# A change to a kernel

A Trainium2 kernel in raw Bass. Each change is traced through the code before it is run; then its result is given, and at the end why.

## The inputs

The reference program's inputs, by name, type and shape:

~~~text
x: float32 [4, 512, 512]
ctx_2048: float32 [4, 512, 512]
mask_1x1xSxS2_fc1: float32 [1, 1, 512, 512]
mask_Bx1xSxS2_ff1: float32 [4, 1, 512, 512]
L0_xattn_ln1_s: float32 [512]
L0_xattn_ln1_b: float32 [512]
L0_xattn_w_qkv: float32 [512, 1536]
L0_xattn_b_qkv: float32 [1536]
L0_xattn_w_ao: float32 [512, 512]
L0_xattn_b_ao: float32 [512]
L0_xattn_ln2_s: float32 [512]
L0_xattn_ln2_b: float32 [512]
L0_xattn_w_q: float32 [512, 512]
L0_xattn_b_q: float32 [512]
L0_xattn_w_kv: float32 [512, 1024]
L0_xattn_b_kv: float32 [1024]
L0_xattn_w_co: float32 [512, 512]
L0_xattn_b_co: float32 [512]
L0_xattn_ln3_s: float32 [512]
L0_xattn_ln3_b: float32 [512]
L0_xattn_w1: float32 [512, 2048]
L0_xattn_b1: float32 [2048]
L0_xattn_w2: float32 [2048, 512]
L0_xattn_b2: float32 [512]
L1_xattn_w_q: float32 [512, 512]
L1_xattn_w_k: float32 [512, 512]
L1_xattn_w_v: float32 [512, 512]
L1_xattn_w_o: float32 [512, 512]
L1_xattn_alpha: float32 []
~~~

## The kernel

This version passes the check below. Parts that the changes do not touch are left out, as marked.

~~~python
from contextlib import ExitStack
import concourse.bass as bass
from concourse import mybir
F32 = mybir.dt.float32
F32R = mybir.dt.float32r
ALU = mybir.AluOpType
ACT = mybir.ActivationFunctionType
P = 128
B, S, H = 4, 512, 512
NH, HD = 16, 32
T = S // P
C = H // P
FF = 4 * H
M = FF // P
GH = P // HD
G = NH // GH
TILES = NH * T
EPS = 1e-5
HI, LO = 0, 1
PASSES = ((HI, HI), (LO, HI), (HI, LO))
def wait(eng, sem, value):
    if not isinstance(value, int) or value > 0:
        eng.wait_ge(sem, value)
def hold(dve, sem, value, cell):
    wait(dve, sem, value)
    dve.memset(cell, 0.0)
def over_batch(eng, step):
    step(0)
    with eng.Fori(1, B) as b:
        step(b)
class Place:
    def __init__(self, nc, ctx, phase):
        self.nc, self.ctx, self.phase, self.sems = nc, ctx, phase, []
    def sb(self, name, shape, dt=F32):
        return self.ctx.enter_context(self.nc.sbuf_tensor(f"{self.phase}_{name}", shape, dt))
    def sem(self, name):
        self.sems.append(self.ctx.enter_context(self.nc.semaphore(f"{self.phase}_{name}")))
        return self.sems[-1]
    def clear_sems(self):
        with self.nc.Block() as block:
            @block.sync
            def _(sp):
                for s in self.sems:
                    sp.sem_clear(s)
def chunks(w):
    return w.rearrange("(c p) n -> p c n", p=P)
def tiles(x, b):
    return x[b, :, :].rearrange("(t p) n -> p t n", p=P)
def row(v, n):
    return v.rearrange("(a n) -> a n", a=1).broadcast_to([P, n])
def project_phase(nc, name, ps, ident, x, norm, transposed, natural, scratch):
    blocks = [w for w, _, _ in transposed] + [w for w, _ in natural]
    nb, nt = len(blocks), len(transposed)
    outs = nb * G
    with ExitStack() as ctx, ExitStack() as work:
        pl = Place(nc, ctx, name)
        staged = pl.sb("staged", [P, nb, C, H])
        w = pl.sb("w", [P, nb, 2, C, H], F32R)
        xt = pl.sb("xt", [P, T, H])
        xh = pl.sb("xh", [P, T, H]) if norm else xt
        stats = pl.sb("stats", [P, T, 6])
        mv = pl.sb("mv", [P, T, 2])
# ... lines 63 to 69 left out
        xT = pl.sb("xT", [P, 2, C, S], F32R)
        bcol = pl.sb("bcol", [P, max(nt, 1), G])
        brow = pl.sb("brow", [P, H])
        out = pl.sb("out", [P, 4, 2, S], F32R)
# ... lines 74 to 88 left out
        stored = [pl.sem(f"stored{i}") for i in range(4)]
        turn_bank = lambda n: ps[:, n % 2, :]
        made_bank = lambda n: ps[:, 4 + n % 4, :]
        block = work.enter_context(nc.Block())
        @block.sync
        def _(sp):
            loads = [(staged[:, i], chunks(blocks[i])) for i in range(nb)]
            loads += [(bcol[:, i, :], bias) for i, (_, bias, _) in enumerate(transposed)]
            loads += [(brow[:], row(bias, H)) for _, bias in natural]
            if norm:
                loads += [(ln_s[:], norm[0]), (ln_b[:], norm[1])]
            sp.dma_start(xt[:], tiles(x, 0)).then_inc(x_in, 16)
            for to, src in loads:
                sp.dma_start(to, src).then_inc(w_in, 16)
            def step(b):
                if not isinstance(b, int):
                    if norm:
                        wait(sp, normed, b * T)
                    else:
                        wait(sp, turned, b * C)
                    sp.dma_start(xt[:], tiles(x, b)).then_inc(x_in, 16)
                for n in range(outs):
                    wait(sp, ready, b * outs + n + 1)
                    blk, g = divmod(n, G)
                    if blk < nt:
                        to = scratch["heads"][transposed[blk][2], b, g, :, :, :]
                        sp.dma_start(to.rearrange("k p n -> p k n"), out[:, n % 4].bitcast(F32))\
                          .then_inc(stored[n % 4], 16)
                    else:
                        sp.dma_start(scratch["v"][b, :, g, :], out[:, n % 4, 0, :].bitcast(F32))\
                          .then_inc(stored[n % 4], 16)
            over_batch(sp, step)
            for s in stored:
                sp.wait_ge(s, 16 * B * outs // 4)
        @block.scalar
        def _(act):
            n_in = 16 * (nb + nt + len(natural) + (2 if norm else 0))
            act.wait_ge(w_in, n_in)
            for i in range(nb):
                act.activation(w[:, i, HI], staged[:, i], ACT.Copy).then_inc(w_hi, 1)
            act.wait_ge(eps_set, 1)
            def step(b):
                if norm:
                    act.wait_ge(stat, b * (2 * T + 1) + 2 * T)
                    act.activation(std[:], mv[:, :, 1], ACT.Sqrt, bias=eps[:, 0:1]).then_inc(std_done, 1)
                for c in range(C):
                    n = b * C + c
                    wait(act, cut, n - 1)
                    act.wait_ge(turned, n + 1)
                    if norm:
                        act.activation(full[:, c % 2], turn_bank(c), ACT.Identity, bias=ln_b[:, c:c + 1],
                                       scale=ln_s[:, c:c + 1]).then_inc(full_done, 1)
                    else:
                        act.activation(full[:, c % 2], turn_bank(c), ACT.Copy).then_inc(full_done, 1)
                for n in range(nt * G):
                    blk, g = divmod(n, G)
                    use = b * (outs // 4) + n // 4
                    wait(act, stored[n % 4], 16 * use)
                    act.wait_ge(made, b * outs + n + 1)
                    act.activation(out[:, n % 4, HI], made_bank(n), ACT.Identity, bias=bcol[:, blk, g:g + 1])\
                       .then_inc(rounded, 1)
            over_batch(act, step)
        @block.vector
        def _(dve):
            dve.memset(eps[:], EPS).then_inc(eps_set, 1)
            dve.wait_ge(w_in, 16 * (nb + nt + len(natural) + (2 if norm else 0)))
            for i in range(nb):
                dve.wait_ge(w_hi, i + 1)
                dve.tensor_tensor(w[:, i, LO], staged[:, i], w[:, i, HI].bitcast(F32), ALU.subtract)\
                   .then_inc(w_lo, 1)
            def step(b):
                dve.wait_ge(x_in, 16 * b + 16)
                if norm:
                    done = b * (2 * T + 1)
                    for t in range(T):
                        dve.bn_stats(stats[:, t, :], xt[:, t, :]).then_inc(stat, 1)
                    hold(dve, stat, done + T, held[:, 0:1])
                    for t in range(T):
                        dve.bn_aggr(mv[:, t, :], stats[:, t, :]).then_inc(stat, 1)
                    dve.wait_ge(std_done, b + 1)
                    dve.reciprocal(rstd[:], std[:]).then_inc(stat, 1)
                    dve.wait_ge(stat, done + 2 * T + 1)
                    wait(dve, turned, b * C)
                    for t in range(T):
                        dve.tensor_scalar(xh[:, t, :], xt[:, t, :], mv[:, t, 0:1], rstd[:, t:t + 1],
                                          ALU.subtract, ALU.mult).then_inc(normed, 1)
                wait(dve, made, b * outs)
                for c in range(C):
                    n = b * C + c
                    dve.wait_ge(full_done, n + 1)
                    dve.tensor_copy(xT[:, HI, c], full[:, c % 2]).then_inc(hi_done, 1)
                    dve.wait_ge(hi_done, n + 1)
                    dve.tensor_tensor(xT[:, LO, c], full[:, c % 2], xT[:, HI, c].bitcast(F32), ALU.subtract)\
                       .then_inc(cut, 1)
                for n in range(outs):
                    blk, g = divmod(n, G)
                    use = b * (outs // 4) + n // 4
                    if blk < nt:
                        dve.wait_ge(rounded, b * nt * G + n + 1)
                        dve.scalar_tensor_tensor(out[:, n % 4, LO], made_bank(n), bcol[:, blk, g:g + 1],
                                                 out[:, n % 4, HI].bitcast(F32), ALU.add, ALU.subtract)\
                           .then_inc(ready, 1)
                    else:
                        wait(dve, stored[n % 4], 16 * use)
                        dve.wait_ge(made, b * outs + n + 1)
                        dve.tensor_tensor(out[:, n % 4, 0].bitcast(F32), made_bank(n), brow[:], ALU.add)\
                           .then_inc(ready, 1)
            over_batch(dve, step)
        @block.tensor
        def _(pe):
            def step(b):
                for c in range(C):
                    n = b * C + c
                    wait(pe, full_done, n - 1)
                    if c == 0:
                        if norm:
                            pe.wait_ge(normed, b * T + T)
                        else:
                            pe.wait_ge(x_in, 16 * b + 16)
                    for t in range(T):
                        mm = pe.transpose(turn_bank(c)[:, t * P:(t + 1) * P], xh[:, t, c * P:(c + 1) * P], ident[:])
                    mm.then_inc(turned, 1)
                pe.wait_ge(cut, b * C + C)
                pe.wait_ge(w_lo, nb)
                for n in range(outs):
                    blk, g = divmod(n, G)
                    wait(pe, ready, b * outs + n - 3)
                    k = 0
                    for c in range(C):
                        for a, m in PASSES:
                            part = slice(g * P, (g + 1) * P)
                            if blk < nt:
                                lhsT, rhs = w[:, blk, a, c, part], xT[:, m, c, :]
                            else:
                                lhsT, rhs = xT[:, a, c, part], w[:, blk, m, c, :]
                            mm = pe.matmul(made_bank(n), lhsT, rhs, start=(k == 0), stop=(k == 3 * C - 1))
                            k += 1
                    mm.then_inc(made, 1)
            over_batch(pe, step)
        work.close()
        pl.clear_sems()
def attention_phase(nc, name, ps, ident, scratch, q_slot, k_slot, mask, w_o, b_o, x, x_out):
    per_seq_mask = mask.shape[0] == B
    SLOTS = 8
    RING = 8
    ADD_LAG = 2
    LAG = 4
    TAKE_LAG = LAG - 1
    with ExitStack() as ctx, ExitStack() as work:
        pl = Place(nc, ctx, name)
        qs = pl.sb("qs", [3 * HD, SLOTS, S], F32R)
        ks = pl.sb("ks", [3 * HD, SLOTS, S], F32R)
        v = pl.sb("v", [P, T, H])
        msk = pl.sb("msk", [P, T, S])
        away = pl.sb("away", [P, T, S])
        tile = pl.sb("tile", [P, RING, S])
        least = pl.sb("least", [P, RING])
        held = pl.sb("held", [P, 2])
        rowsum = pl.sb("rowsum", [P, 2, GH, T])
        inv = pl.sb("inv", [P, GH, T])
        spread = pl.sb("spread", [P, T, GH, HD])
        ones = pl.sb("ones", [P, GH, HD])
        scale = pl.sb("scale", [P, S])
        pT = pl.sb("pT", [P, 2, GH, T, S])
        cn = pl.sb("cn", [P, S])
        cT = pl.sb("cT", [P, 2, G, S], F32R)
        w = pl.sb("w", [P, 2, C, H], F32R)
        xt = pl.sb("xt", [P, T, H])
        brow = pl.sb("brow", [P, H])
        xo = pl.sb("xo", [P, 2, H])
        staged = pT[:, 0, :, 0, :]
        w_in, w_hi, w_lo = pl.sem("w_in"), pl.sem("w_hi"), pl.sem("w_lo")
        head_in = [pl.sem(f"head_in{i}") for i in range(SLOTS)]
        v_in, mask_in, x_in = pl.sem("v_in"), pl.sem("mask_in"), pl.sem("x_in")
        away_done = pl.sem("away_done")
        scores = pl.sem("scores")
        masked = pl.sem("masked")
        added = pl.sem("added")
        probs = pl.sem("probs")
        turned = pl.sem("turned")
        taken = pl.sem("taken")
        ones_set = pl.sem("ones_set")
        inv_done = pl.sem("inv_done")
        spread_done = pl.sem("spread_done")
        scale_turned = pl.sem("scale_turned")
        scale_done = pl.sem("scale_done")
        ctx_made = pl.sem("ctx_made")
        ctx_done = pl.sem("ctx_done")
        ctx_hi, ctx_lo = pl.sem("ctx_hi"), pl.sem("ctx_lo")
        with_bias = pl.sem("with_bias")
        out_made = pl.sem("out_made")
        out_ready = pl.sem("out_ready")
        stored = [pl.sem(f"stored{i}") for i in range(2)]
        score_bank = lambda i: ps[:, i % 2, :]
        turn_bank = lambda i: ps[:, 2 + i % 2, :]
        out_bank = lambda i: ps[:, 4 + i % 2, :]
        ctx_bank = ps[:, 6, :]
        scale_bank = ps[:, 7, :]
        block = work.enter_context(nc.Block())
        def over_sequences(eng, step, late):
            step(0, None)
            with eng.Fori(1, B) as b:
                step(b, b - 1)
            for i in range(TILES):
                late(B - 1, i)
        PV_AT = LAG + 3
        @block.sync
        def _(sp):
            sp.dma_start(staged, chunks(w_o)).then_inc(w_in, 16)
            sp.dma_start(brow[:], row(b_o, H)).then_inc(w_in, 16)
            if not per_seq_mask:
                sp.dma_start(msk[:], tiles(mask[:, 0], 0)).then_inc(mask_in, 16)
            def store(b):
                for t in range(T):
                    wait(sp, out_ready, b * T + t + 1)
                    sp.dma_start(x_out[b, t * P:(t + 1) * P, :], xo[:, t % 2, :]).then_inc(stored[t % 2], 16)
            def late(b, i):
                if i == 32:
                    store(b)
            def step(b, before):
                if per_seq_mask:
                    wait(sp, masked, b * TILES)
                    wait(sp, away_done, b)
                    sp.dma_start(msk[:], tiles(mask[:, 0], b)).then_inc(mask_in, 16)
                for h in range(NH):
                    g, j = divmod(h, GH)
                    s, mine = h % SLOTS, slice(j * HD, (j + 1) * HD)
                    wait(sp, scores, b * TILES + (h - SLOTS + 1) * T)
                    q, k = (scratch["heads"][n, b, g, :, mine, :] for n in (q_slot, k_slot))
                    sp.dma_start(qs[0:2 * HD, s].bitcast(F32), q)\
                      .then_inc(head_in[s], 16)
                    sp.dma_start(qs[2 * HD:3 * HD, s].bitcast(F32), q[HI]).then_inc(head_in[s], 16)
                    sp.dma_start(ks[0:HD, s].bitcast(F32), k[HI]).then_inc(head_in[s], 16)
                    sp.dma_start(ks[HD:3 * HD, s].bitcast(F32), k).then_inc(head_in[s], 16)
                    if h == 4:
                        wait(sp, ctx_made, b * G)
                        sp.dma_start(v[:], scratch["v"][b, :, :, :]).then_inc(v_in, 16)
                    if before is not None and h == 8:
                        late(before, 32)
                    if h == 9:
                        wait(sp, out_ready, b * T)
                        sp.dma_start(xt[:], tiles(x, b)).then_inc(x_in, 16)
            over_sequences(sp, step, late)
            for s in stored:
                sp.wait_ge(s, 16 * B * T // 2)
        @block.gpsimd
        def _(pool):
            def spread_group(b, g):
                wait(pool, inv_done, b * G + g + 1)
                wait(pool, scale_turned, b * G + g)
                for t in range(T):
                    pool.tensor_tensor(spread[:, t], inv[:, :, t:t + 1].broadcast_to([P, GH, HD]), ones[:],
                                       ALU.mult).then_inc(spread_done, 1)
            def rest_of_group(b, g):
                wait(pool, ctx_hi, b * G + g + 1)
                pool.tensor_tensor(cT[:, LO, g], cn[:], cT[:, HI, g].bitcast(F32), ALU.subtract).then_inc(ctx_lo, 1)
            def late(b, i):
                if i == 4:
                    spread_group(b, G - 1)
                if i == 8:
                    rest_of_group(b, G - 1)
            def step(b, before):
                if before is not None:
                    late(before, 4)
                    late(before, 8)
                for g in range(G - 1):
                    spread_group(b, g)
                    rest_of_group(b, g)
                wait(pool, x_in, 16 * b + 16)
                for t in range(T):
                    pool.tensor_tensor(xt[:, t, :], xt[:, t, :], brow[:], ALU.add).then_inc(with_bias, 1)
            pool.memset(ones[:], 1.0).then_inc(ones_set, 1)
            pool.wait_ge(ones_set, 1)
            pool.wait_ge(w_in, 32)
            over_sequences(pool, step, late)
        @block.scalar
        def _(act):
            def end_group(b, g, i):
                if i == 8:
                    wait(act, scale_turned, b * G + g + 1)
                    wait(act, ctx_done, b * G + g)
                    act.activation(scale[:], scale_bank, ACT.Copy).then_inc(scale_done, 1)
                if i == 11:
                    wait(act, ctx_done, b * G + g + 1)
                    if g == 0:
                        wait(act, out_made, b * T)
                    act.activation(cT[:, HI, g], cn[:], ACT.Copy).then_inc(ctx_hi, 1)
            def take(b, n):
                h, t = divmod(n, T)
                g, j = divmod(h, GH)
                if n % (GH * T) == 0:
                    wait(act, ctx_made, b * G + g - 1)
                act.wait_ge(turned, b * TILES + n + 1)
                act.activation(pT[:, g % 2, j, :, t * P:(t + 1) * P],
                               turn_bank(n).rearrange("p (k q) -> p k q", k=T), ACT.Copy).then_inc(taken, 1)
            def late(b, i):
                if i < TAKE_LAG:
                    take(b, TILES - TAKE_LAG + i)
                if i < GH * T:
                    end_group(b, G - 1, i)
            def step(b, before):
                for i in range(TILES):
                    h, t = divmod(i, T)
                    g, j = divmod(h, GH)
                    if t == 0 and j == 0:
                        wait(act, inv_done, b * G + g - 1)
                    act.wait_ge(added, b * TILES + i + 1)
                    act.activation(tile[:, i % RING], tile[:, i % RING], ACT.Exp, scale=-1.0,
                                   bias=least[:, i % RING:i % RING + 1],
                                   accum_out=rowsum[:, g % 2, j, t:t + 1]).then_inc(probs, 1)
                    if before is not None:
                        late(before, i)
                    if i >= TAKE_LAG:
                        take(b, i - TAKE_LAG)
                    if g > 0:
                        end_group(b, g - 1, i % (GH * T))
            act.wait_ge(w_in, 32)
            act.activation(w[:, HI], staged, ACT.Copy).then_inc(w_hi, 1)
            act.wait_ge(w_lo, 1)
            over_sequences(act, step, late)
        @block.vector
        def _(dve):
            def add(b, n):
                t = n % T
                dve.tensor_tensor_reduce(out=tile[:, n % RING], in0=tile[:, n % RING], in1=away[:, t, :],
                                         scale=1.0, scalar=3.0e38, op0=ALU.add, op1=ALU.min,
                                         accum_out=least[:, n % RING:n % RING + 1]).then_inc(added, 1)
            def end_group(b, g, i):
                if i == 4:
                    wait(dve, probs, b * TILES + (g + 1) * GH * T)
                    wait(dve, spread_done, (b * G + g) * T)
                    dve.reciprocal(inv[:], rowsum[:, g % 2]).then_inc(inv_done, 1)
                if i == 10:
                    wait(dve, scale_done, b * G + g + 1)
                    wait(dve, ctx_made, b * G + g + 1)
                    wait(dve, ctx_lo, b * G + g)
                    dve.tensor_tensor(cn[:], ctx_bank, scale[:], ALU.mult).then_inc(ctx_done, 1)
            def out_tile(b, t):
                wait(dve, with_bias, b * T + t + 1)
                wait(dve, stored[t % 2], 16 * (b * (T // 2) + t // 2))
                wait(dve, out_made, b * T + t + 1)
                dve.tensor_tensor(xo[:, t % 2], out_bank(t), xt[:, t, :], ALU.add).then_inc(out_ready, 1)
            def late(b, i):
                if i < GH * T:
                    end_group(b, G - 1, i)
                if i in (16, 20, 24, 28):
                    out_tile(b, (i - 16) // 4)
            def last_adds(b):
                hold(dve, masked, b * TILES + TILES, held[:, 0:1])
                add(b, TILES - 2)
                add(b, TILES - 1)
            def make_away(b):
                wait(dve, added, b * TILES)
                dve.wait_ge(mask_in, 16 * b + 16)
                dve.tensor_scalar(away[:], msk[:], -10000.0, 10000.0, ALU.mult, ALU.add).then_inc(away_done, 1)
                hold(dve, away_done, b + 1, held[:, 1:2])
            def step(b, before):
                if per_seq_mask or before is None:
                    if before is not None:
                        last_adds(before)
                    make_away(b)
                for i in range(TILES):
                    wait(dve, turned, b * TILES + i - RING + 1)
                    wait(dve, scores, b * TILES + i + 1)
                    wait(dve, masked, b * TILES + i - ADD_LAG + 1)
                    dve.scalar_tensor_tensor(tile[:, i % RING], score_bank(i), -float(HD) ** -0.5, msk[:, i % T, :],
                                             ALU.mult, ALU.mult).then_inc(masked, 1)
                    if i >= ADD_LAG:
                        add(b, i - ADD_LAG)
                    elif before is not None and not per_seq_mask:
                        add(before, TILES + i - ADD_LAG)
                    if before is not None:
                        late(before, i)
                    if i >= GH * T:
                        end_group(b, i // (GH * T) - 1, i % (GH * T))
            dve.wait_ge(w_hi, 1)
            dve.tensor_tensor(w[:, LO], staged, w[:, HI].bitcast(F32), ALU.subtract).then_inc(w_lo, 1)
            step(0, None)
            with dve.Fori(1, B) as b:
                step(b, b - 1)
            last_adds(B - 1)
            for i in range(TILES):
                late(B - 1, i)
        @block.tensor
        def _(pe):
            def turn(b, n):
                wait(pe, taken, b * TILES + n - 1)
                wait(pe, probs, b * TILES + n + 1)
                for k in range(T):
                    mm = pe.transpose(turn_bank(n)[:, k * P:(k + 1) * P], tile[:, n % RING, k * P:(k + 1) * P], ident[:])
                mm.then_inc(turned, 1)
            def end_group(b, g, i):
                if i == 7:
                    wait(pe, spread_done, (b * G + g + 1) * T)
                    wait(pe, scale_done, b * G + g)
                    for t in range(T):
                        mm = pe.transpose(scale_bank[:, t * P:(t + 1) * P],
                                          spread[:, t].rearrange("p j d -> p (j d)"), ident[:])
                    mm.then_inc(scale_turned, 1)
                if i == PV_AT:
                    if g == 0:
                        wait(pe, v_in, 16 * b + 16)
                    wait(pe, ctx_done, b * G + g)
                    wait(pe, taken, b * TILES + (g + 1) * GH * T)
                    for k in range(T):
                        for j in range(GH):
                            h = g * GH + j
                            mm = pe.matmul(ctx_bank[j * HD:(j + 1) * HD, :], v[:, k, h * HD:(h + 1) * HD],
                                           pT[:, g % 2, j, k, :], start=(k == 0), stop=(k == T - 1))
                    mm.then_inc(ctx_made, 1)
            def out_tile(b, t):
                wait(pe, ctx_lo, b * G + G)
                wait(pe, out_ready, b * T + max(t - 1, 0))
                n = 0
                for c in range(C):
                    for a, m in PASSES:
                        mm = pe.matmul(out_bank(t), cT[:, a, c, t * P:(t + 1) * P], w[:, m, c, :],
                                       start=(n == 0), stop=(n == 3 * C - 1))
                        n += 1
                mm.then_inc(out_made, 1)
            def late(b, i):
                if i < LAG:
                    turn(b, TILES - LAG + i)
                if i < GH * T:
                    end_group(b, G - 1, i)
                if i in (15, 19, 23, 27):
                    out_tile(b, (i - 15) // 4)
            def step(b, before):
                for i in range(TILES):
                    h, t = divmod(i, T)
                    s = h % SLOTS
                    if t == 0:
                        use = b * (NH // SLOTS) + h // SLOTS + 1
                        pe.wait_ge(head_in[s], 64 * use)
                    wait(pe, masked, b * TILES + i - 1)
                    pe.matmul(score_bank(i), qs[:, s, t * P:(t + 1) * P], ks[:, s, :], start=True, stop=True)\
                      .then_inc(scores, 1)
                    if before is not None:
                        late(before, i)
                    if i >= LAG:
                        turn(b, i - LAG)
                    if i >= GH * T:
                        end_group(b, i // (GH * T) - 1, i % (GH * T))
            over_sequences(pe, step, late)
        work.close()
        pl.clear_sems()
def mlp_phase(nc, name, ps, ident, x, norm, w1, b1, w2, b2, x_out):
    with ExitStack() as ctx, ExitStack() as work:
        pl = Place(nc, ctx, name)
        w1s = pl.sb("w1s", [P, 2, C, FF], F32R)
        w2s = pl.sb("w2s", [P, 2, M, H], F32R)
        staged = pl.sb("staged", [P, 2, FF])
        xt = pl.sb("xt", [P, T, H])
        stats = pl.sb("stats", [P, T, 6])
        mv = pl.sb("mv", [P, T, 2])
        std = pl.sb("std", [P, T])
        rstd = pl.sb("rstd", [P, T])
        eps = pl.sb("eps", [P, 1])
        held = pl.sb("held", [P, 1])
        ln_s = pl.sb("ln_s", [P, C])
        ln_b = pl.sb("ln_b", [P, C])
        b1c = pl.sb("b1c", [P, M])
        brow = pl.sb("brow", [P, H])
        xT = pl.sb("xT", [P, 2, C, S], F32R)
        gel = pl.sb("gel", [P, 2, S])
        hT = pl.sb("hT", [P, 2, 2, S], F32R)
        xo = pl.sb("xo", [P, 2, H])
        xh = staged[:, 0].rearrange("p (t n) -> p t n", t=T)
        full = staged[:, 1, 0:2 * S].rearrange("p (a n) -> p a n", a=2)
# ... lines 558 to 567 left out
        with_bias = pl.sem("with_bias")
        out_ready = pl.sem("out_ready")
        stored = [pl.sem(f"stored{i}") for i in range(2)]
        turn_bank = lambda n: ps[:, n % 2, :]
        hid_bank = lambda n: ps[:, 2 + n % 2, :]
        out_bank = lambda t: ps[:, 4 + t, :]
        PIECES = 2 * C
        w1_piece = lambda n, part: w1s[:, part, n, :]
        w2_piece = lambda n, part: w2s[:, part, (n - C) * T:(n - C + 1) * T, :].rearrange("p m n -> p (m n)")
        piece = lambda n, part: w1_piece(n, part) if n < C else w2_piece(n, part)
        block = work.enter_context(nc.Block())
        @block.sync
        def _(sp):
            for n in range(PIECES):
                wait(sp, w_lo, n - 1)
                if n < C:
                    src = w1[n * P:(n + 1) * P, :]
                    to = staged[:, n % 2]
                else:
                    src = w2[(n - C) * FF // C:(n - C + 1) * FF // C, :].rearrange("(m p) n -> p m n", p=P)
                    to = staged[:, n % 2].rearrange("p (m n) -> p m n", n=H)
                sp.dma_start(to, src).then_inc(staged_in[n % 2], 16)
                if n == 0:
                    for to, src in ((ln_s[:], norm[0]), (ln_b[:], norm[1]),
                                    (b1c[:], b1), (brow[:], row(b2, H))):
                        sp.dma_start(to, src).then_inc(par_in, 16)
            def step(b):
                wait(sp, out_ready, b * T)
                sp.dma_start(xt[:], tiles(x, b)).then_inc(x_in, 16)
                for t in range(T):
                    sp.wait_ge(out_ready, b * T + t + 1)
                    sp.dma_start(x_out[b, t * P:(t + 1) * P, :], xo[:, t % 2, :]).then_inc(stored[t % 2], 16)
            over_batch(sp, step)
            for s in stored:
                sp.wait_ge(s, 16 * B * T // 2)
        @block.gpsimd
        def _(pool):
            def step(b):
                pool.wait_ge(normed, b * T + T)
                for t in range(T):
                    pool.tensor_tensor(xt[:, t, :], xt[:, t, :], brow[:], ALU.add).then_inc(with_bias, 1)
            pool.wait_ge(par_in, 64)
            over_batch(pool, step)
        @block.scalar
        def _(act):
            act.wait_ge(par_in, 64)
            act.wait_ge(eps_set, 1)
            for n in range(PIECES):
                act.wait_ge(staged_in[n % 2], 16 * (n // 2 + 1))
                act.activation(piece(n, HI), staged[:, n % 2], ACT.Copy).then_inc(w_hi, 1)
            act.wait_ge(w_lo, PIECES)
            def step(b):
                act.wait_ge(stat, b * (2 * T + 1) + 2 * T)
                act.activation(std[:], mv[:, :, 1], ACT.Sqrt, bias=eps[:, 0:1]).then_inc(std_done, 1)
                for c in range(C):
                    n = b * C + c
                    wait(act, cut, n - 1)
                    act.wait_ge(turned, n + 1)
                    act.activation(full[:, c % 2], turn_bank(c), ACT.Identity, bias=ln_b[:, c:c + 1],
                                   scale=ln_s[:, c:c + 1]).then_inc(full_done, 1)
                for m in range(M):
                    n = b * M + m
                    wait(act, gel_cut, n - 1)
                    act.wait_ge(hid_made, n + 1)
                    act.activation(gel[:, m % 2], hid_bank(m), ACT.Gelu_apprx_tanh, bias=b1c[:, m:m + 1])\
                       .then_inc(gel_done, 1)
            over_batch(act, step)
        @block.vector
        def _(dve):
            dve.memset(eps[:], EPS).then_inc(eps_set, 1)
            for n in range(PIECES):
                dve.wait_ge(w_hi, n + 1)
                dve.tensor_tensor(piece(n, LO), staged[:, n % 2], piece(n, HI).bitcast(F32), ALU.subtract)\
                   .then_inc(w_lo, 1)
            dve.wait_ge(w_lo, PIECES)
            def step(b):
                done = b * (2 * T + 1)
                dve.wait_ge(x_in, 16 * b + 16)
                for t in range(T):
                    dve.bn_stats(stats[:, t, :], xt[:, t, :]).then_inc(stat, 1)
                hold(dve, stat, done + T, held[:, 0:1])
                for t in range(T):
                    dve.bn_aggr(mv[:, t, :], stats[:, t, :]).then_inc(stat, 1)
                dve.wait_ge(std_done, b + 1)
                dve.reciprocal(rstd[:], std[:]).then_inc(stat, 1)
                dve.wait_ge(stat, done + 2 * T + 1)
                wait(dve, turned, b * C)
                for t in range(T):
                    dve.tensor_scalar(xh[:, t, :], xt[:, t, :], mv[:, t, 0:1], rstd[:, t:t + 1],
                                      ALU.subtract, ALU.mult).then_inc(normed, 1)
                wait(dve, hid_made, b * M)
                for c in range(C):
                    n = b * C + c
                    dve.wait_ge(full_done, n + 1)
                    dve.tensor_copy(xT[:, HI, c], full[:, c % 2]).then_inc(hi_done, 1)
                    dve.wait_ge(hi_done, n + 1)
                    dve.tensor_tensor(xT[:, LO, c], full[:, c % 2], xT[:, HI, c].bitcast(F32), ALU.subtract)\
                       .then_inc(cut, 1)
                for m in range(M):
                    n = b * M + m
                    wait(dve, hid_used, n - 1)
                    dve.wait_ge(gel_done, n + 1)
                    dve.tensor_copy(hT[:, m % 2, HI], gel[:, m % 2]).then_inc(gel_hi, 1)
                    dve.wait_ge(gel_hi, n + 1)
                    dve.tensor_tensor(hT[:, m % 2, LO], gel[:, m % 2], hT[:, m % 2, HI].bitcast(F32), ALU.subtract)\
                       .then_inc(gel_cut, 1)
                dve.wait_ge(with_bias, b * T + T)
                dve.wait_ge(hid_used, b * M + M)
                for t in range(T):
                    wait(dve, stored[t % 2], 16 * (b * (T // 2) + t // 2))
                    dve.tensor_tensor(xo[:, t % 2], out_bank(t), xt[:, t, :], ALU.add).then_inc(out_ready, 1)
            over_batch(dve, step)
        @block.tensor
        def _(pe):
            pe.wait_ge(w_lo, PIECES)
            def step(b):
                pe.wait_ge(normed, b * T + T)
                for c in range(C):
                    wait(pe, full_done, b * C + c - 1)
                    for t in range(T):
                        mm = pe.transpose(turn_bank(c)[:, t * P:(t + 1) * P], xh[:, t, c * P:(c + 1) * P], ident[:])
                    mm.then_inc(turned, 1)
                pe.wait_ge(cut, b * C + C)
                for m in range(M + 2):
                    if m < M:
                        wait(pe, gel_done, b * M + m - 1)
                        n = 0
                        for c in range(C):
                            for a, r in PASSES:
                                mm = pe.matmul(hid_bank(m), w1s[:, a, c, m * P:(m + 1) * P], xT[:, r, c, :],
                                               start=(n == 0), stop=(n == 3 * C - 1))
                                n += 1
                        mm.then_inc(hid_made, 1)
                    k = m - 2
                    if k >= 0:
                        if k == 0:
                            wait(pe, out_ready, b * T)
                        pe.wait_ge(gel_cut, b * M + k + 1)
                        for t in range(T):
                            for n, (a, r) in enumerate(PASSES):
                                mm = pe.matmul(out_bank(t), hT[:, k % 2, a, t * P:(t + 1) * P], w2s[:, r, k, :],
                                               start=(k == 0 and n == 0), stop=(k == M - 1 and n == 2))
                        mm.then_inc(hid_used, 1)
            over_batch(pe, step)
        work.close()
        pl.clear_sems()
def last_phase(nc, name, ps, ident, x, enc, w_q, w_k, w_v, w_o, alpha, x_out):
    with ExitStack() as ctx, ExitStack() as work:
# ... lines 716 to 720 left out
        al = pl.sb("al", [P, 1])
        xt = pl.sb("xt", [P, 2, T, H])
        xT = pl.sb("xT", [P, 2, 2, C, S], F32R)
        gT = pl.sb("gT", [P, 2, C, S], F32R)
# ... lines 725 to 730 left out
        pT = pl.sb("pT", [P, 2, 2, T, P], F32R)
        xo = pl.sb("xo", [P, 2, H])
        w_in = pl.sem("w_in")
        pre_made = pl.sem("pre_made")
# ... lines 735 to 748 left out
        delta = pl.sem("delta")
        out_ready = pl.sem("out_ready")
        stored = [pl.sem(f"stored{i}") for i in range(2)]
        N_PRE = 3 * C
        bank2 = lambda n: ps[:, n % 2, :]
        bank4 = lambda n: ps[:, 4 + n % 4, :]
        score_bank = lambda t: ps[:, 2 + t % 2, :]
        block = work.enter_context(nc.Block())
        @block.sync
        def _(sp):
            for i, w in enumerate((w_q, w_k, w_v, w_o)):
                sp.dma_start(ws[:, i], chunks(w)).then_inc(w_in, 16)
            sp.dma_start(al[:], alpha.rearrange("(a n) -> a n", a=1).broadcast_to([P, 1])).then_inc(w_in, 16)
            def step(b):
                wait(sp, turned, b * 2 * C)
                sp.dma_start(xt[:, 1], tiles(enc, b)).then_inc(e_in, 16)
                wait(sp, out_ready, b * T)
                sp.dma_start(xt[:, 0], tiles(x, b)).then_inc(x_in, 16)
                for t in range(T):
                    sp.wait_ge(out_ready, b * T + t + 1)
                    sp.dma_start(x_out[b, t * P:(t + 1) * P, :], xo[:, t % 2, :]).then_inc(stored[t % 2], 16)
            over_batch(sp, step)
            for s in stored:
                sp.wait_ge(s, 16 * B * T // 2)
        @block.scalar
        def _(act):
            for n in range(N_PRE):
                i, c = divmod(n, C)
                act.wait_ge(pre_made, n + 1)
                to = woT[:, c, :] if i == 0 else (kq, vo)[i - 1][:, HI, c, :]
                act.activation(to, bank4(n), ACT.Copy).then_inc(pre_hi, 1)
            def step(b):
                for n in range(2 * C):
                    act.wait_ge(turned, b * 2 * C + n + 1)
                    if n == 0:
                        wait(act, scores, b * T)
                    act.activation(xT[:, 1 - n // C, HI, n % C], bank2(n), ACT.Copy).then_inc(turn_hi, 1)
                for n in range(2 * C):
                    act.wait_ge(made, b * 2 * C + n + 1)
                    if n == 0:
                        wait(act, delta, b * T)
                    to = gT[:, HI, n, :] if n < C else u[:, HI, n - C, :]
                    act.activation(to, bank4(n), ACT.Copy).then_inc(made_hi, 1)
                for t in range(T):
                    act.wait_ge(least_done, b * T + t + 1)
                    if t == 0:
                        wait(act, inv_done, b)
                    act.activation(sc[:, t], sc[:, t], ACT.Exp, scale=-1.0, bias=least[:, t:t + 1],
                                   accum_out=rowsum[:, t:t + 1]).then_inc(probs, 1)
                for t in range(T):
                    wait(act, delta, b * T + t - 1)
                    act.wait_ge(p_turned, b * T + t + 1)
                    act.activation(pT[:, t % 2, HI].rearrange("p k q -> p (k q)"), bank2(t), ACT.Copy)\
                       .then_inc(p_hi, 1)
            over_batch(act, step)
        @block.vector
        def _(dve):
            dve.wait_ge(w_in, 80)
            for n in range(C, N_PRE):
                i, c = divmod(n, C)
                dve.wait_ge(pre_hi, n + 1)
                w = (kq, vo)[i - 1]
                dve.tensor_tensor(w[:, LO, c, :], bank4(n), w[:, HI, c, :].bitcast(F32), ALU.subtract)\
                   .then_inc(pre_done, 1)
            def step(b):
                for n in range(2 * C):
                    which = 1 - n // C
                    dve.wait_ge(turn_hi, b * 2 * C + n + 1)
                    dve.tensor_tensor(xT[:, which, LO, n % C], bank2(n), xT[:, which, HI, n % C].bitcast(F32),
                                      ALU.subtract).then_inc(cut, 1)
                for n in range(2 * C):
                    dve.wait_ge(made_hi, b * 2 * C + n + 1)
                    to = gT[:, :, n, :] if n < C else u[:, :, n - C, :]
                    dve.tensor_tensor(to[:, LO], bank4(n), to[:, HI].bitcast(F32), ALU.subtract).then_inc(made_cut, 1)
                for t in range(T):
                    dve.wait_ge(scores, b * T + t + 1)
                    wait(dve, p_turned, b * T)
                    dve.tensor_scalar(sc[:, t], score_bank(t), -float(H) ** -0.5, None, ALU.mult, ALU.min,
                                      accum_out=least[:, t:t + 1]).then_inc(least_done, 1)
                dve.wait_ge(probs, b * T + T)
                dve.reciprocal(inv[:], rowsum[:]).then_inc(inv_done, 1)
                dve.wait_ge(inv_done, b + 1)
                dve.tensor_scalar(by[:], inv[:], al[:, 0:1], None, ALU.mult).then_inc(by_done, 1)
                for t in range(T + 1):
                    if t < T:
                        dve.wait_ge(p_hi, b * T + t + 1)
                        dve.tensor_tensor(pT[:, t % 2, LO].rearrange("p k q -> p (k q)"), bank2(t),
                                          pT[:, t % 2, HI].rearrange("p k q -> p (k q)").bitcast(F32),
                                          ALU.subtract).then_inc(p_cut, 1)
                    if t == 0:
                        dve.wait_ge(by_done, b + 1)
                    else:
                        k = t - 1
                        wait(dve, stored[k % 2], 16 * (b * (T // 2) + k // 2))
                        dve.wait_ge(delta, b * T + k + 1)
                        dve.scalar_tensor_tensor(xo[:, k % 2], bank4(k), by[:, k:k + 1], xt[:, 0, k, :],
                                                 ALU.mult, ALU.add).then_inc(out_ready, 1)
            over_batch(dve, step)
        @block.tensor
        def _(pe):
            pe.wait_ge(w_in, 80)
            for n in range(N_PRE):
# ... lines 851 to 855 left out
                if i == 0:
                    for k in range(C):
                        mm = pe.transpose(bank4(n)[:, k * P:(k + 1) * P], ws[:, 3, k, c * P:(c + 1) * P], ident[:])
                else:
                    if i == 2 and c == 0:
                        pe.wait_ge(pre_hi, C)
                    for k in range(C):
                        if i == 1:
                            lhsT, rhs = ws[:, 1, k, c * P:(c + 1) * P], ws[:, 0, k, :]
                        else:
                            lhsT, rhs = ws[:, 2, k, c * P:(c + 1) * P], woT[:, k, :]
                        mm = pe.matmul(bank4(n), lhsT, rhs, start=(k == 0), stop=(k == C - 1))
                mm.then_inc(pre_made, 1)
            pe.wait_ge(pre_done, 2 * C)
            def product(bank, stationary, moving):
                n = 0
                for c in range(C):
                    for a, r in PASSES:
                        mm = pe.matmul(bank, stationary(a, c), moving(r, c), start=(n == 0), stop=(n == 3 * C - 1))
                        n += 1
                return mm
            def step(b):
                for n in range(2 * C):
                    which, c = 1 - n // C, n % C
                    if n == 0:
                        pe.wait_ge(e_in, 16 * b + 16)
                        wait(pe, p_cut, b * T)
                    if n == C:
                        pe.wait_ge(x_in, 16 * b + 16)
                    wait(pe, cut, b * 2 * C + n - 1)
                    for t in range(T):
                        mm = pe.transpose(bank2(n)[:, t * P:(t + 1) * P], xt[:, which, t, c * P:(c + 1) * P], ident[:])
                    mm.then_inc(turned, 1)
                pe.wait_ge(cut, b * 2 * C + 2 * C)
                for n in range(2 * C):
                    wait(pe, made_cut, b * 2 * C + n - 3)
                    wait(pe, out_ready, b * T)
                    part = slice((n % C) * P, (n % C + 1) * P)
                    if n < C:
                        mm = product(bank4(n), lambda a, c: kq[:, a, c, part], lambda r, c: xT[:, 1, r, c, :])
                    else:
                        mm = product(bank4(n), lambda a, c: xT[:, 1, a, c, part], lambda r, c: vo[:, r, c, :])
                    mm.then_inc(made, 1)
                for t in range(T):
                    pe.wait_ge(made_cut, b * 2 * C + C)
                    wait(pe, least_done, b * T + t - 1)
                    part = slice(t * P, (t + 1) * P)
                    product(score_bank(t), lambda a, c: xT[:, 0, a, c, part], lambda r, c: gT[:, r, c, :])\
                        .then_inc(scores, 1)
                pe.wait_ge(made_cut, b * 2 * C + 2 * C)
                def turn(t):
                    pe.wait_ge(probs, b * T + t + 1)
                    wait(pe, p_cut, b * T + t - 1)
                    for k in range(T):
                        mm = pe.transpose(bank2(t)[:, k * P:(k + 1) * P], sc[:, t, k * P:(k + 1) * P], ident[:])
                    mm.then_inc(p_turned, 1)
                turn(0)
                for t in range(T):
                    if t + 1 < T:
                        turn(t + 1)
                    pe.wait_ge(p_cut, b * T + t + 1)
                    product(bank4(t), lambda a, c: pT[:, t % 2, a, c, :], lambda r, c: u[:, r, c, :]).then_inc(delta, 1)
            over_batch(pe, step)
def layer_and_cross_attention_kernel(nc, a, out):
    with ExitStack() as ctx:
        scratch = {
            "heads": nc.dram_tensor("heads", [4, B, G, 2, P, S], F32, kind="Internal").ap(),
            "v": nc.dram_tensor("v_scratch", [B, P, T, H], F32, kind="Internal").ap(),
        }
        cross = {
            "heads": scratch["heads"],
            "v": nc.dram_tensor("cross_v_scratch", [B, P, T, H], F32, kind="Internal").ap(),
        }
        x1 = nc.dram_tensor("x1", [B, S, H], F32, kind="Internal").ap()
        x2 = nc.dram_tensor("x2", [B, S, H], F32, kind="Internal").ap()
        x3 = nc.dram_tensor("x3", [B, S, H], F32, kind="Internal").ap()
        ps = ctx.enter_context(nc.psum_tensor("ps", [P, 8, S], F32))
        ident = ctx.enter_context(nc.sbuf_tensor("ident", [P, P], F32))
        zeroed = ctx.enter_context(nc.semaphore("zeroed"))
        ident_set = ctx.enter_context(nc.semaphore("ident_set"))
        with nc.Block() as block:
            @block.gpsimd
            def _(pool):
                nc.gpsimd.memset(ident[:], 0.0).then_inc(zeroed, 1)
                pool.wait_ge(zeroed, 1)
                nc.gpsimd.affine_select(out=ident[:], in_=ident[:], compare_op=ALU.not_equal, fill=1.0, base=0,
                                        pattern=[[-1, P]], channel_multiplier=1).then_inc(ident_set, 1)
                pool.wait_ge(ident_set, 1)
# ... lines 944 to 964 left out
_INS = ["x", "ctx_2048", "mask_1x1xSxS2_fc1", "mask_Bx1xSxS2_ff1", "L0_xattn_ln1_s", "L0_xattn_ln1_b",
# ... lines 966 to 969 left out
_COLUMNS = ["L0_xattn_ln1_s", "L0_xattn_ln1_b", "L0_xattn_b_qkv", "L0_xattn_ln2_s", "L0_xattn_ln2_b",
            "L0_xattn_b_q", "L0_xattn_b_kv", "L0_xattn_ln3_s", "L0_xattn_ln3_b", "L0_xattn_b1"]
def kernel(**inputs):
# ... lines 973 to 980 left out
    for name, a in given.items():
        a = _np.ascontiguousarray(a)
        arrays[f"in_{name}"] = a
        args[name] = nc.dram_tensor(f"in_{name}", a.shape, _mybir.dt.from_np(a.dtype), kind="ExternalInput").ap()
    out = nc.dram_tensor("out_0", (B, S, H), F32, kind="ExternalOutput").ap()
# ... lines 986 to 989 left out
~~~

## The check

Each version is built for the chip and then run in the instruction-level simulator with its race detector on. The run must end, and the outputs must be finite and agree with the reference within bounds. A version can fail by a data race, a semaphore race, a deadlock, NaN or inf, wrong values, a read of memory that it has not written, or a refusal by the build. The simulator fills memory that was never written with NaN and refuses most reads of bytes that still belong to an earlier tile. The race detector takes semaphore waits and drains, with what follows from them, as order. Queue order serves between TensorE's matmuls and transposes, except in the row-tile case below; on another engine it does not order a compute instruction's write after an earlier compute instruction's read, whatever the distance. It also counts as data races, when nothing orders them, two engines on one PSUM bank and 32-partition quadrant, reads included; two matmuls from different row tiles of one tiling mode into one bank and quadrant; and two Pool instructions in which different Q7 cores both read or both write the same 16 partitions, the cores being counted from each operand's start partition. A wait on an engine's compute instruction covers its earlier compute instructions. Most reads of SBUF or PSUM bytes last written under another tensor's name are refused, padding included.

## Change 1, to the kernel above

~~~diff
--- before.py
+++ after.py
@@ -231,7 +231,8 @@
     per_seq_mask = mask.shape[0] == B
     SLOTS = 8
     RING = 8
-    ADD_LAG = 2
+    BANKS = 3
+    ADD_LAG = 1
     LAG = 4
     TAKE_LAG = LAG - 1
     with ExitStack() as ctx, ExitStack() as work:
@@ -279,11 +280,12 @@
         out_made = pl.sem("out_made")
         out_ready = pl.sem("out_ready")
         stored = [pl.sem(f"stored{i}") for i in range(2)]
-        score_bank = lambda i: ps[:, i % 2, :]
-        turn_bank = lambda i: ps[:, 2 + i % 2, :]
-        out_bank = lambda i: ps[:, 4 + i % 2, :]
+        score_bank = lambda i: ps[:, i % BANKS, :]
+        turn_bank = lambda i: ps[:, BANKS + i % BANKS, :]
         ctx_bank = ps[:, 6, :]
-        scale_bank = ps[:, 7, :]
+        out_bank = scale_bank = ps[:, 7, :]
+        def last_user(i):
+            return i - BANKS if i >= BANKS else max(k for k in range(-BANKS, 0) if (k + TILES) % BANKS == i)
         block = work.enter_context(nc.Block())
         def over_sequences(eng, step, late):
             step(0, None)
@@ -292,6 +294,7 @@
             for i in range(TILES):
                 late(B - 1, i)
         PV_AT = LAG + 3
+        OUT_AT = (14, 18, 22, 29)
         @block.sync
         def _(sp):
             sp.dma_start(staged, chunks(w_o)).then_inc(w_in, 16)
@@ -364,11 +367,11 @@
         @block.scalar
         def _(act):
             def end_group(b, g, i):
-                if i == 8:
+                if i == 9:
                     wait(act, scale_turned, b * G + g + 1)
                     wait(act, ctx_done, b * G + g)
                     act.activation(scale[:], scale_bank, ACT.Copy).then_inc(scale_done, 1)
-                if i == 11:
+                if i == 13:
                     wait(act, ctx_done, b * G + g + 1)
                     if g == 0:
                         wait(act, out_made, b * T)
@@ -418,7 +421,7 @@
                     wait(dve, probs, b * TILES + (g + 1) * GH * T)
                     wait(dve, spread_done, (b * G + g) * T)
                     dve.reciprocal(inv[:], rowsum[:, g % 2]).then_inc(inv_done, 1)
-                if i == 10:
+                if i == 12:
                     wait(dve, scale_done, b * G + g + 1)
                     wait(dve, ctx_made, b * G + g + 1)
                     wait(dve, ctx_lo, b * G + g)
@@ -427,12 +430,12 @@
                 wait(dve, with_bias, b * T + t + 1)
                 wait(dve, stored[t % 2], 16 * (b * (T // 2) + t // 2))
                 wait(dve, out_made, b * T + t + 1)
-                dve.tensor_tensor(xo[:, t % 2], out_bank(t), xt[:, t, :], ALU.add).then_inc(out_ready, 1)
+                dve.tensor_tensor(xo[:, t % 2], out_bank, xt[:, t, :], ALU.add).then_inc(out_ready, 1)
             def late(b, i):
                 if i < GH * T:
                     end_group(b, G - 1, i)
-                if i in (16, 20, 24, 28):
-                    out_tile(b, (i - 16) // 4)
+                if i - 1 in OUT_AT:
+                    out_tile(b, OUT_AT.index(i - 1))
             def last_adds(b):
                 hold(dve, masked, b * TILES + TILES, held[:, 0:1])
                 add(b, TILES - 2)
@@ -472,15 +475,16 @@
         @block.tensor
         def _(pe):
             def turn(b, n):
-                wait(pe, taken, b * TILES + n - 1)
+                wait(pe, taken, b * TILES + last_user(n) + 1)
                 wait(pe, probs, b * TILES + n + 1)
                 for k in range(T):
                     mm = pe.transpose(turn_bank(n)[:, k * P:(k + 1) * P], tile[:, n % RING, k * P:(k + 1) * P], ident[:])
                 mm.then_inc(turned, 1)
             def end_group(b, g, i):
-                if i == 7:
+                if i == 8:
                     wait(pe, spread_done, (b * G + g + 1) * T)
-                    wait(pe, scale_done, b * G + g)
+                    if g == 0:
+                        wait(pe, out_ready, (b - 1) * T + T - 1)
                     for t in range(T):
                         mm = pe.transpose(scale_bank[:, t * P:(t + 1) * P],
                                           spread[:, t].rearrange("p j d -> p (j d)"), ident[:])
@@ -498,11 +502,13 @@
                     mm.then_inc(ctx_made, 1)
             def out_tile(b, t):
                 wait(pe, ctx_lo, b * G + G)
-                wait(pe, out_ready, b * T + max(t - 1, 0))
+                next_scale = t == T - 1 and not isinstance(b, int)
+                wait(pe, scale_done, b * G + G + next_scale)
+                wait(pe, out_ready, b * T + t)
                 n = 0
                 for c in range(C):
                     for a, m in PASSES:
-                        mm = pe.matmul(out_bank(t), cT[:, a, c, t * P:(t + 1) * P], w[:, m, c, :],
+                        mm = pe.matmul(out_bank, cT[:, a, c, t * P:(t + 1) * P], w[:, m, c, :],
                                        start=(n == 0), stop=(n == 3 * C - 1))
                         n += 1
                 mm.then_inc(out_made, 1)
@@ -511,8 +517,8 @@
                     turn(b, TILES - LAG + i)
                 if i < GH * T:
                     end_group(b, G - 1, i)
-                if i in (15, 19, 23, 27):
-                    out_tile(b, (i - 15) // 4)
+                if i in OUT_AT:
+                    out_tile(b, OUT_AT.index(i))
             def step(b, before):
                 for i in range(TILES):
                     h, t = divmod(i, T)
@@ -520,7 +526,7 @@
                     if t == 0:
                         use = b * (NH // SLOTS) + h // SLOTS + 1
                         pe.wait_ge(head_in[s], 64 * use)
-                    wait(pe, masked, b * TILES + i - 1)
+                    wait(pe, masked, b * TILES + last_user(i) + 1)
                     pe.matmul(score_bank(i), qs[:, s, t * P:(t + 1) * P], ks[:, s, :], start=True, stop=True)\
                       .then_inc(scores, 1)
                     if before is not None:
~~~

### Trace

1. The diff in order.
 - Constants: `BANKS = 3` is new and `ADD_LAG` goes from 2 to 1, which touches `masked`, `added`, `tile` and `least`.
 - Banks: scores use 0..2, turns use 3..5, ctx stays on 6, and `out_bank` and `scale_bank` both use 7. `last_user` is new.
 - `OUT_AT = (14, 18, 22, 29)` is new.
 - ScalarE: the scale copy moves from 8 to 9, and the cT copy from 11 to 13.
 - VectorE: the cn multiply moves from 10 to 12. Output tiles read bank 7 at 15, 19, 23 and 30.
 - TensorE: `turn` and score waits use `last_user`. The scale transposes move from 7 to 8, with their `scale_done` wait replaced by an `out_ready` wait for g = 0. drop

2. Banks and `last_user`. TILES is 64 and 64 % 3 = 1. For i = 0 the candidates k = -3, -2, -1 give 61 % 3 = 1, 62 % 3 = 2 and 63 % 3 = 0, so `last_user(0)` = -1, `last_user(1)` = -3 and `last_user(2)` = -2. These are the true previous users of banks 0, 1 and 2. For i = 3 it is 0, and for i = 63 it is 60. The score wait for i = 3 is `masked` >= 64b + 1, which means tile 0 has been read out. For turns, n = 0 waits `taken` >= 64b and n = 60 waits 64b + 58, so tile 57 has been taken. In sequence 0 the values for n < 3 are 0, -2 and -1, which `wait` skips; nothing of this phase used those banks before. The reuse is ordered on both rings.

3. Does the skewed pipeline still move? At trip i, TensorE scores i after masking of i - 3, then turns i - 4 after `probs` of i - 4 and the take of i - 7. VectorE masks i after the turn of i - 8 (RING = 8) and the score of i. ScalarE's exp of i needs `added` >= 64b + i + 1, given by VectorE trip i + 1, which needs score i + 1, and that needs masking of i - 2. ScalarE's take of i - 3 needs the turn issued at TensorE trip i + 1, after its score. All of these point to earlier work. At the seam, take(before, 63) on ScalarE trip 2 needs the turn of TensorE trip 3, whose score needs only masking of tile 0. No cycle.

4. Bank 7, scale against output. For the last group of `before`: transposes at TensorE 8, ScalarE copy at 9, VectorE cn at 12, cT HI at 13, GpSimd LO next, output matmuls at 14. The first `out_tile` waits `scale_done` >= 4b + 4, so the copy has read bank 7. Tiles 1 and 2 wait `out_ready` for the preceding read. Group 0 of the new sequence transposes at trip 24 after `out_ready` >= 4(b - 1) + 3, so three output tiles have been read. Tile 3 at trip 29 then waits `scale_done` >= 4·before + 5, which is the new group 0's copy from ScalarE trip 25. In the final tail b is an int, so `next_scale` is false and the wait is 16, equal to 4 · 4.

5. Is group 1's transpose at trip 40 ordered after VectorE's read of output tile 3 at trip 30? It waits `spread_done`; GpSimd's spread waits `inv_done`, whose reciprocal VectorE issues at trip 36, after that read. A wait on an engine's compute instruction covers its earlier compute instructions, so this is ordered. The dropped `scale_done` wait is implied the same way: cn of group g - 1 waits `scale_done`, and the reciprocal of group g follows cn on VectorE.

6. Can TensorE stall at trip 14? It waits `ctx_lo`, which needs ScalarE trip 13. Exp 13 needs `added` for tile 13, from VectorE trip 14, which needs score 14 (issued before the stall) and the turn of tile 6. ScalarE takes through tile 9 by trip 12, turned at TensorE trip 13. Trip 29 needs `scale_done` from ScalarE 25 and `out_ready` from VectorE 23. ScalarE's cT copy for group 0 at trip 29 waits `out_made`, which TensorE trip 29 supplies without needing that copy. No deadlock.

7. `ADD_LAG = 1` in the body. At trip i the wait is `masked` >= 64b + i, so tiles 0..i - 1 are masked, and the branch `add(b, i - ADD_LAG)` adds tile i - 1. Trip 1 adds tile 0, trip 32 adds tile 31, trip 63 adds tile 62. With a shared mask, trip 0 of the next sequence runs `add(before, TILES + i - ADD_LAG)` = tile 63, once, after `masked` >= 64b. Those reads are ordered after their writes.

8. Where is the rest added at a sequence's end without that branch? `last_adds` is untouched: `hold(dve, masked, b * TILES + TILES, held[:, 0:1])`, `add(b, TILES - 2)`, `add(b, TILES - 1)`. It adds tiles 62 and 63. Under lag 2 trip 63 stopped at tile 61. Under lag 1 trip 63 has already added tile 62, so tile 62 is added twice.

9. Follow b = 3 in the shared-mask form, where no earlier extra exists. `added` is 192 before the sequence. After trip 63, 63 adds bring it to 255. ScalarE's exp of tile 62 waits `added` >= 192 + 63 = 255, which is met. It reads and writes `tile[:, 6]` and reads `least[:, 6:7]`. VectorE meanwhile waits only for `masked` >= 256, then issues the second `add(3, 62)`, which reads and writes `tile[:, 6]` and writes `least[:, 6:7]`. No wait on `probs` that covers exp 62 stands before it, since the last group's `probs` wait is in `end_group`, after `last_adds`. Exp 62 and the second add are unordered in both directions.

10. The extra increment takes `added` to 256. Exp of tile 63 waits 192 + 64 = 256, so the duplicate satisfies it while `add(3, 63)` has yet to write `tile[:, 7]` and `least[:, 7:8]`. That is a second unordered pair. With a per-sequence mask `last_adds(before)` does the same from the first seam, and every later `added` wait is met one add early. All `added` increments come from VectorE's one in-order queue, so the defect appears as data races. The count is only too high, so it blocks nobody.

11. Build side: every changed operand remains a 512-column fp32 bank written by TensorE or read by ScalarE or VectorE, and SBUF does not grow. `layer_and_cross_attention_kernel` is partly left out, so which mask form runs first is unseen. Both forms reach `last_adds(B - 1)`.

12. Ranking: the duplicate add of tile 62 against ScalarE's exp is certain in every attention call, as is exp 63 being released too soon. Wrong values could follow, but the detector should meet the overlap first. The new bank sharing holds. The forecast is a data race on `tile` and `least` at the end of a sequence.

Verdict before the run: it fails with a data race (chance of passing: 3 in 100).

### Result

The version failed with a data race.

~~~text
RaceCondition: Single-core race (core 0)
READ(self_att_tile) without proper synchronization with prior op WRITE(self_att_tile) which is DVE instruction #1017, but this READ is only synchronized with DVE instructions through #1016.
Prior Instruction I-3743 : DVE TENSOR_TENSOR_REDUCE_ADD_MIN out=[dt.float32@self_att_tile_set+3072:[[4096, 128], [1, 512]], dt.float32@self_att_least_set+6:[[8, 128], [1, 1]]] in=[dt.float32@self_att_tile_set+3072:[[4096, 128], [1, 512]], dt.float32@self_att_away_set+1024:[[2048, 128], [1, 512]], 300000000000000000000000000000000000000, 1] isa_opcode=174 verify=True op_name=TENSOR_TENSOR_REDUCE_ADD_MIN rd1_en=True subdim=0 shape=CustomDveShape.TTSS imm2=0.0 row=1 perf_max=0 stateful=False 
Current Instruction I-3748 : DVE TENSOR_TENSOR_REDUCE_ADD_MIN out=[dt.float32@self_att_tile_set+3072:[[4096, 128], [1, 512]], dt.float32@self_att_least_set+6:[[8, 128], [1, 1]]] in=[dt.float32@self_att_tile_set+3072:[[4096, 128], [1, 512]], dt.float32@self_att_away_set+1024:[[2048, 128], [1, 512]], 300000000000000000000000000000000000000, 1] isa_opcode=174 verify=True op_name=TENSOR_TENSOR_REDUCE_ADD_MIN rd1_en=True subdim=0 shape=CustomDveShape.TTSS imm2=0.0 row=1 perf_max=0 stateful=False 
~~~

## Trying a fix

Steps 8 and 9 found it: at offset 3072 of `self_att_tile_set` (slot 6) and `self_att_least_set+6`, I-3748 is the second add of tile 62. It reads what I-3743, DVE instruction #1017, wrote, with waits only through #1016. `last_adds` must add tile 63 alone.

~~~diff
--- before.py
+++ after.py
@@ -439,5 +439,4 @@
             def last_adds(b):
                 hold(dve, masked, b * TILES + TILES, held[:, 0:1])
-                add(b, TILES - 2)
                 add(b, TILES - 1)
             def make_away(b):
~~~

Each tile is now added once, so `added` gains 64 per sequence and exp 62 and exp 63 wait for their own adds; the hold on `masked` still orders the last add. The patch brings no new wait. What remains is the risk that the early stop hid a fault in the sharing of bank 7 or in the seam waits, but those orders, recounted at trips 14 to 30, 40 and in the tail, close. Chance of passing: 91 in 100.

The patched version passed the check.

The run confirms that dropping the second add of tile 62 leaves no race, and that the bank sharing and seam waits pass too; the patched version was not run on a chip. The patch cures the fault, adds no order and gives up neither an overlap nor a part of the change. `add(b, TILES - 1)` is right only while `ADD_LAG` is 1; the literal stays matched by hand.

## Why change 1 failed

The message decides the rule: a VectorE read of bytes that an earlier VectorE instruction wrote needs a wait covering that write or an explicit drain. `hold` waits for `masked` to reach `b * TILES + TILES`, which covers the masking of tile 63 and what precedes it, but not the add issued after it. Under `ADD_LAG = 2` trip 63 stopped at tile 61, so no tile repeated.

For the reported pair, the Trainium skill's VectorE page measured one intervening instruction as enough, and the `held` memset intervenes. A chip would still be exposed: the second add rewrites tile 62 beside ScalarE's exp, and the surplus increment releases exp 63 before its add. That chip harm was not run.

The trace in hindsight. The forecast of a data race on `tile` and `least` was right. Step 8 decided it, by finding tile 62 added in trip 63 and again in `last_adds`. The reported pair is the two VectorE adds; the trace never listed it, naming instead exp 62 against the second add and exp 63 against its add. Those follow from the code, but the message does not show them.

Step 9 is false in "`added` is 192 before the sequence": in the shared-mask form it is 191, and trip 0's add of the previous tile 63 makes 192; the later 255 holds. Step 10 is false in "every later `added` wait is met one add early": with a per-sequence mask each seam adds one, so the surplus is 1, 2, 3 in sequences 1, 2, 3.

The patched version passes with the shared banks of steps 2 to 6 intact, and has neither exp fault.

To carry over. When a software-pipeline lag changes, recount the drain code after the loop: it must issue exactly the items the last trip left over. Check too that waits or explicit drains cover every compute instruction of the loop that touches the same bytes as a drained item, where one of the two writes them; among compute instructions, only between TensorE's matmuls and transposes does queue order serve, except in the row-tile case.
